# A change to a kernel

A Trainium2 kernel in Tile for eight cores. Each change is traced through the code before it is run; then its result is given, and at the end why.

## The inputs

From the reference program:

~~~python
kernel_name = 'mk_adaln_d1_jaxref_r8_7c14a1'
~~~

The reference program's inputs, by name, type and shape, before any split over the cores:

~~~text
L0_attn_x: bfloat16 [8, 512, 128]
L0_attn_A: bfloat16 [64, 64]
L0_attn_Bw: bfloat16 [64, 128]
L0_attn_Bb: bfloat16 [64]
L0_attn_Cw: bfloat16 [128, 64]
L0_attn_Cb: bfloat16 [128]
L0_attn_Dw: bfloat16 [128, 128]
L0_attn_Db: bfloat16 [128]
L0_attn_W_ih: bfloat16 [384, 128]
L0_attn_b_ih: bfloat16 [384]
L0_attn_W_hh: bfloat16 [384, 128]
L0_attn_b_hh: bfloat16 [384]
L0_attn_proj_w: bfloat16 [128, 128]
L0_attn_proj_b: bfloat16 [128]
L0_attn_gate_w: bfloat16 [2, 128]
L0_attn_gate_b: bfloat16 [2]
L0_ffn_gate_w: bfloat16 [8, 128]
L0_ffn_w1: bfloat16 [8, 128, 512]
L0_ffn_b1: bfloat16 [8, 512]
L0_ffn_w2: bfloat16 [8, 512, 128]
L0_ffn_b2: bfloat16 [8, 128]
L0_c: bfloat16 [8, 128]
L0_wmod: bfloat16 [128, 768]
~~~

## The kernel

This version passes the check below.

~~~python
from contextlib import ExitStack
from concourse import mybir
import concourse.bass as bass
from concourse.masks import make_identity
F32 = mybir.dt.float32
BF = mybir.dt.bfloat16
F16 = mybir.dt.float16
I32 = mybir.dt.int32
AF = mybir.ActivationFunctionType
ALU = mybir.AluOpType
AX = mybir.AxisListType
ET = mybir.EngineType
CORES = ("core_a", "core_b", "hbm")
T = 512
D = 128
NG = 12
WU = 56
C = 8
NJ = 32
TOL_G = 2.0 ** -3.5
TOL_S = 2.0 ** -4
def input_shard_spec():
    return {"L0_attn_x": (CORES, None, None), "L0_c": (CORES, None)}
def kernel(tc, ins, outs):
    nc = tc.nc
    out = outs[0]
    g = lambda n: ins["L0_attn_" + n]
    te, ve, se, gp, sy = nc.tensor, nc.vector, nc.scalar, nc.gpsimd, nc.sync
    with ExitStack() as ctx:
        cp = ctx.enter_context(tc.tile_pool(name="const", bufs=1))
        wk = ctx.enter_context(tc.tile_pool(name="work", bufs=2))
        pp = ctx.enter_context(tc.tile_pool(name="psum", bufs=1, space=bass.MemoryType.PSUM))
        def bank(tag, shape, dt=F32):
            return pp.tile(shape, dt, name=tag, tag=tag)
        def toks(i, off=0):
            lo = off + 256 * (i // 2) + i % 2
            return slice(lo, lo + 255, 2)
        def load(eng, name, shape, src):
            t = cp.tile(shape, BF, name=name)
            dst = t[:].rearrange("p (a b) d -> p a (b d)", b=2) if name == "x" else t[:]
            eng.dma_start(out=dst, in_=src)
            return t
        order = tc.manual_schedule(engines={ET.PE, ET.Activation, ET.DVE, ET.Pool})
        order.__enter__()
        zer = cp.tile([128, 4, 128], F16, name="zer")
        ve.memset(zer[:], 0.0)
        eps = cp.tile([128, 1], F32, name="eps")
        ve.memset(eps[:], 1e-5)
        x = load(sy, "x", [128, 4, D], ins["L0_attn_x"][0].rearrange("(a p b) d -> p a b d", p=128, b=2).rearrange("p a b d -> p a (b d)"))
        wmod = load(gp, "wmod", [128, 768], ins["L0_wmod"][:, :])
        wih = load(se, "wih", [128, 3, D], g("W_ih")[:, :].rearrange("(c p) d -> p c d", p=128))
        ccol = load(sy, "ccol", [128, 1], ins["L0_c"][0].unsqueeze(1))
        se.preload_act_table_set("natural_log_exp_and_others")
        whh = load(se, "whh", [128, 3, D], g("W_hh")[:, :].rearrange("(c p) d -> p c d", p=128))
        bih = load(sy, "bih", [1, 384], g("b_ih")[:].unsqueeze(0))
        bhh = load(sy, "bhh", [1, 384], g("b_hh")[:].unsqueeze(0))
        sBw = load(sy, "sBw", [64, D], g("Bw")[:, :])
        sA = load(sy, "sA", [64, 2, 64], g("A")[:, :].unsqueeze(1).to_broadcast([64, 2, 64]))
        bbr = load(sy, "bbr", [1, 2, 64], g("Bb")[:].unsqueeze(0).unsqueeze(0).to_broadcast([1, 2, 64]))
        idb = cp.tile([128, 128], BF, name="idb")
        make_identity(nc, idb[:])
        sDw = load(sy, "sDw", [128, D], g("Dw")[:, :])
        sPw = load(sy, "sPw", [128, D], g("proj_w")[:, :])
        sCw = load(sy, "sCw", [128, 2, 64], g("Cw")[:, :].unsqueeze(1).to_broadcast([128, 2, 64]))
        sgw = load(sy, "sgw", [2, D], g("gate_w")[:, :])
        cbr = load(sy, "cbr", [1, D], g("Cb")[:].unsqueeze(0))
        dbr = load(sy, "dbr", [1, D], g("Db")[:].unsqueeze(0))
        pbr = load(sy, "pbr", [1, D], g("proj_b")[:].unsqueeze(0))
        gbr = load(sy, "gbr", [1, 2], g("gate_b")[:].unsqueeze(0))
        fgw = load(sy, "fgw", [8, D], ins["L0_ffn_gate_w"][:, :])
        b1r = load(sy, "b1r", [32, D], ins["L0_ffn_b1"][:, :].rearrange("e (c p) -> (e c) p", p=128))
        b2r = load(sy, "b2r", [8, D], ins["L0_ffn_b2"][:, :])
        w2 = load(sy, "w2", [128, 32, D], ins["L0_ffn_w2"][:, :, :].rearrange("e (c p) h -> p (e c) h", p=128))
        w1 = load(sy, "w1", [128, 8, 512], ins["L0_ffn_w1"][:, :, :].rearrange("e h f -> h e f"))
        ones = cp.tile([1, D], BF, name="ones")
        gp.memset(ones[:], 1.0)
        half = cp.tile([1, 1], BF, name="half")
        gp.memset(half[:], 0.5)
        idh = cp.tile([128, 128], F16, name="idh")
        gp.tensor_copy(idh[:], idb[:])
        atb = cp.tile([128, 128], BF, name="atb")
        gp.memset(atb[:], 0.0)
        bxp = cp.tile([128, WU + 256], F16, name="bxp")
        G = [cp.tile([128, T + 2], F16, name=f"G{i}") for i in range(2)]
        for t_ in G:
            gp.memset(t_[:, 0:2], 0.0)
        GL = G[(NG - 1) % 2]
        INJ = cp.tile([128, 4, 4, 128], F16, name="INJ")
        nw = cp.tile([128, 192], F16, name="nw")
        idf = cp.tile([128, 128], F32, name="idf")
        w8 = cp.tile([128, 8], F32, name="w8")
        oneb = cp.tile([128, 1], BF, name="oneb")
        nid = nw[:, 64:192]
        gp.memset(nw[:], 0.0)
        gp.tensor_scalar(nid, idh[:], -1.0, None, ALU.mult)
        gp.tensor_copy(idf[:], idb[:])
        gp.memset(oneb[:], 1.0)
        zt = [[cp.tile([128, 130], F16, name=f"z{j}_{q}") for q in range(2)] for j in range(4)]
        hT = cp.tile([128, T], F16, name="hT")
        wihT = cp.tile([128, 3, D], BF, name="wihT")
        whhT = cp.tile([128, 3, D], BF, name="whhT")
        bwT = cp.tile([128, 64], BF, name="bwT")
        oW = cp.tile([128, 3, D], F16, name="oW")
        cwT, dwT, pwT = oW[:, 0, :], oW[:, 1, :], oW[:, 2, :]
        gwT = cp.tile([128, 2], BF, name="gwT")
        fb_ = cp.tile([128, 40], F32, name="fb_")
        fgT, b1T = fb_[:, 0:8], fb_[:, 8:40]
        modc = cp.tile([128, 4], F32, name="modc")
        bcol = cp.tile([128, 7], F32, name="bcol")
        gab = cp.tile([128, 2, D], F32, name="gab")
        gaB, gbB = gab[:, 0, :], gab[:, 1, :]
        gx = cp.tile([128, 4, 2], F32, name="gx")
        ybr = cp.tile([1, 2, D], F16, name="ybr")
        w2g = cp.tile([128, 32, D], BF, name="w2g")
        b2g = cp.tile([8, D], F16, name="b2g")
        S = cp.tile([128, 256], F16, name="S")
        Sw = cp.tile([128, NJ], F16, name="Sw")
        Shi = cp.tile([128, 256], BF, name="Shi")
        Slo = cp.tile([128, 256], BF, name="Slo")
        st = cp.tile([128, 4, 6], F32, name="st")
        mv = cp.tile([128, 4, 2], F32, name="mv")
        sd = cp.tile([128, 4], F32, name="sd")
        rs = cp.tile([128, 4], F32, name="rs")
        xn = cp.tile([128, 4, D], F16, name="xn")
        csb = cp.tile([128, 128], F16, name="csb")
        cc_ = cp.tile([128, 3], F32, name="cc_")
        def keep_clock(n, tag="X3"):
            warm = bank(tag, [128, 512])
            for _ in range(n):
                te.matmul(warm[:], zer[:, 0, :], zer[:].rearrange("p a b -> p (a b)"), start=True, stop=True)
        keep_clock(6)
        wtp = bank("ZA", [128, 3, D], BF)
        for k in range(3):
            te.transpose(wtp[:, k, :], wih[:, k, :], idb[:])
        keep_clock(1)
        wtq = bank("s0", [128, 3, D], BF)
        for k in range(3):
            te.transpose(wtq[:, k, :], whh[:, k, :], idb[:])
        keep_clock(1)
        for i in range(4):
            ve.bn_stats(st[:, i, :], x[:, i, :])
        ve.tensor_scalar(cc_[:, 0:1], ccol[:], -80.0, None, ALU.max)
        for i in range(4):
            ve.bn_aggr(mv[:, i, :], st[:, i, :])
        se.activation(cc_[:, 1:2], cc_[:, 0:1], AF.Exp, scale=-1.0)
        se.activation(sd[:], mv[:, :, 1], AF.Ln, bias=eps[:])
        ve.tensor_copy(wihT[:, 0:2, :], wtp[:, 0:2, :])
        ve.tensor_scalar(cc_[:, 1:2], cc_[:, 1:2], 1.0, None, ALU.add)
        ve.tensor_copy(wihT[:, 2, :], wtp[:, 2, :])
        ve.reciprocal(cc_[:, 2:3], cc_[:, 1:2])
        ve.tensor_scalar(csb[:], ccol[:].to_broadcast([128, 128]), cc_[:, 2:3], None, ALU.mult)
        se.activation(rs[:], sd[:], AF.Exp, scale=-0.5)
        se.preload_act_table_set("silu_and_others")
        mcp = bank("X0", [128, 16])
        for k, j in enumerate((1, 0, 4, 3)):
            te.matmul(mcp[:, k:k + 1], wmod[:, j * D:(j + 1) * D], csb[:, 0:1], start=True, stop=True)
        mbp = bank("X2", [128, 256])
        te.matmul(mbp[:, 0:128], csb[:], wmod[:, 256:384], start=True, stop=True)
        te.matmul(mbp[:, 128:256], csb[:], wmod[:, 640:768], start=True, stop=True)
        xtp = [bank(z_, [128, 256], F16) for z_ in ("ZB", "ZA")]
        for i in (3, 0, 1, 2):
            (gp if i == 3 else ve).tensor_scalar(xn[:, i, :], x[:, i, :], mv[:, i, 0:1], rs[:, i:i + 1], ALU.subtract, ALU.mult)
        for i in (0, 1, 2, 3):
            te.transpose(xtp[i // 2][:, i % 2 * D:(i % 2 + 1) * D], xn[:, i, :], idh[:])
        ve.tensor_scalar(modc[:, 0:4:2], mcp[:, 0:4:2], 1.0, None, ALU.add)
        ve.tensor_copy(modc[:, 1:4:2], mcp[:, 1:4:2])
        for j in range(4):
            for q in range(2):
                gp.memset(zt[j][q][:, 0:2], 0.0)
        for e in range(8):
            gp.memset(w8[:, e:e + 1], float(8 - e))
        mcq = bank("X1", [128, 16])
        one_, hf_ = ones[:, 0:1], half[:, 0:1]
        col = lambda row, q: row[:, q * D:(q + 1) * D]
        for k, (rows, wt) in enumerate((
                ((col(bih, 0), col(bhh, 0)), one_), ((col(bih, 1), col(bhh, 1)), one_), ((col(bih, 2),), one_),
                ((col(bhh, 2),), hf_), ((bbr[:].rearrange("o a b -> o (a b)"),), one_),
                ((col(bih, 0), col(bhh, 0)), hf_), ((col(bih, 1), col(bhh, 1)), hf_))):
            for m, row in enumerate(rows):
                te.matmul(mcq[:, k:k + 1], row, wt, start=m == 0, stop=m == len(rows) - 1)
        stp = bank("s1", [128, 128], BF)
        te.transpose(stp[:, 64:128], sBw[:], idb[0:64, 0:64])
        te.transpose(stp[:, 0:64], sA[:].rearrange("m a k -> m (a k)"), idb[0:64, 0:64])
        keep_clock(1)
        ile = lambda ap: ap.rearrange("d (q p) -> d p q", q=2)
        two = lambda ap: ap.rearrange("d (p q) -> d p q", q=2)
        ve.tensor_scalar(two(hT[:, 0:256]), ile(xtp[0][:]), modc[:, 0:1], modc[:, 1:2], ALU.mult, ALU.add)
        se.activation(two(hT[:, 256:512]), ile(xtp[1][:]), AF.Identity, bias=modc[:, 1:2], scale=modc[:, 0:1])
        se.copy(whhT[:, 0:2, :], wtq[:, 0:2, :])
        se.copy(bcol[:], mcq[:, 0:7])
        ve.tensor_copy(bwT[:], stp[:, 64:128])
        ve.tensor_copy(atb[0:64, 0:64], stp[0:64, 0:64])
        ve.tensor_copy(atb[64:128, 64:128], stp[64:128, 0:64])
        ve.tensor_scalar(whhT[:, 2, :], wtq[:, 2, :], 0.5, None, ALU.mult)
        for j in range(3):
            gp.tensor_copy(INJ[:, j, 0, :], bcol[:, 3:4].to_broadcast([128, 128]))
        sg = cp.tile([128, 256], F32, name="sg")
        ab = cp.tile([128, 256], F32, name="ab")
        mbs = cp.tile([128, 256], F32, name="mbs")
        state = [None]
        step_no = [-WU]
        live = {}
        last = []
        def ssm_pe():
            s = step_no[0]
            if s >= C:
                return
            if "ssm" not in live:
                live["ssm"] = bank("s1", [128, 2, NJ])
            p = live["ssm"][:, s % 2, :]
            i0 = WU + s
            te.matmul(p, idh[:], bxp[:, i0:i0 + 8 * (NJ - 1) + 1:8], start=True, stop=state[0] is None)
            if state[0] is not None:
                te.matmul(p, atb[:], state[0], start=False, stop=True)
            live["p"] = p
        def ssm_act():
            s = step_no[0]
            if s >= C:
                return
            step_no[0] += 1
            if s >= 0:
                o = S[:, s:s + 8 * (NJ - 1) + 1:8]
            elif s == -1:
                o = Sw[:]
            else:
                o = wk.tile([128, NJ], F16, name="ss")[:]
            last.append(se.activation(o, live["p"], AF.Silu))
            state[0] = o
        first = cp.tile([128, 2, 4, 128], F16, name="first")
        X = {}
        Z = [bank(z_, [128, 4, 128]) for z_ in ("ZA", "ZB")]
        U = {}
        NU = 4 * NG
        def unit(u):
            if u not in U:
                j = u % 4
                U[u] = {q: wk.tile([128, 128], F16, name=f"{q}{j}")[:] for q in ("tr", "tz", "zc", "pm", "nn")}
                U[u]["z"] = zt[j][(u // 4) % 2]
                if u < 4:
                    U[u]["tr"], U[u]["tz"] = first[:, 0, u, :], first[:, 1, u, :]
            return U[u]
        def zr(u, q):
            return Z[(u + 1 + q) % 2][:, 2 * ((u % 4) // 2) + q, :]
        def pe_inj(u):
            if 4 <= u < NU:
                if u % 4 not in X:
                    X[u % 4] = bank(f"X{u % 4}", [128, 2, 128])
                te.matmul(X[u % 4][:], idh[:], INJ[:, u % 4, 0:2, :], start=True, stop=False, skip_group_check=True)
        def keep_warm(u, n):
            for _ in range(n):
                te.matmul(X[u % 4][:], zer[:, 0, :], zer[:, 0:2, :], start=False, stop=False, skip_group_check=True)
        def pe_w(u):
            if 4 <= u < NU:
                k, j = u // 4, u % 4
                hp = G[(k - 1) % 2][:, 128 * j + 1:128 * j + 129]
                te.matmul(X[j][:, 1, :], whhT[:, 0, :], hp, start=False, stop=False, skip_group_check=True)
                te.matmul(X[j][:, 0, :], whhT[:, 2, :], hp, start=False, stop=True, skip_group_check=True)
        def pe_wz(u):
            if 4 <= u < NU:
                k, j = u // 4, u % 4
                hp = G[(k - 1) % 2][:, 128 * j + 1:128 * j + 129]
                te.matmul(zr(u, 0), idh[:], INJ[:, j, 2, :], start=True, stop=False, skip_group_check=True)
                te.matmul(zr(u, 0), whhT[:, 1, :], hp, start=False, stop=True, skip_group_check=True)
        def act_r(u):
            if 4 <= u < NU:
                j, t_ = u % 4, unit(u)
                se.activation(t_["tr"], X[j][:, 1, :], AF.Tanh, scale=0.5)
        def act_z(u):
            if 4 <= u < NU:
                j, t_ = u % 4, unit(u)
                se.activation(t_["tz"], zr(u, 0), AF.Tanh, scale=0.5)
        def pool_zc(u):
            if 0 <= u < NU:
                gp.tensor_scalar(unit(u)["zc"], unit(u)["tz"], -0.5, 0.5, ALU.mult, ALU.add)
        def pool_zz(u):
            if 0 <= u < NU:
                gp.tensor_scalar(unit(u)["z"][:, 2:130], unit(u)["tz"], 0.5, 0.5, ALU.mult, ALU.add)
        def dve_pm(u):
            if 4 <= u < NU:
                j, t_ = u % 4, unit(u)
                ve.scalar_tensor_tensor(t_["pm"], t_["tr"], 1.0, X[j][:, 0, :], ALU.add, ALU.mult)
            elif u < 4:
                ve.tensor_scalar(unit(u)["pm"], unit(u)["tr"], 1.0, bcol[:, 3:4], ALU.add, ALU.mult)
        def pe_injn(u):
            if 0 <= u < NU:
                te.matmul(zr(u, 1), idh[:], INJ[:, u % 4, 3, :], start=True, stop=False, skip_group_check=True)
        def pe_pm(u):
            if 0 <= u < NU:
                te.matmul(zr(u, 1), idh[:], unit(u)["pm"], start=False, stop=True, skip_group_check=True)
        def act_n(u):
            if 0 <= u < NU:
                last.append(se.activation(unit(u)["nn"], zr(u, 1), AF.Tanh))
        def dve_b(u):
            if 0 <= u:
                t_, lo = unit(u), 128 * (u % 4)
                ve.tensor_tensor(G[(u // 4) % 2][:, lo + 2:lo + 130], t_["zc"], t_["nn"], ALU.mult)
        def dve_scan(u):
            if 0 <= u:
                g_ = G[(u // 4) % 2][:, 128 * (u % 4) + 1:128 * (u % 4) + 130]
                ve.tensor_tensor_scan(g_, unit(u)["z"][:, 1:130], g_, 0.0, ALU.mult, ALU.add)
        flag = cp.tile([1, 1], I32, name="flag")
        def okays():
            ve.tensor_scalar(okb[:], okt[:], 1.0, None, ALU.is_le)
        def decide():
            tot = bank("X1", [1, 1])
            for q in range(3):
                live["tot"] = te.matmul(tot[:], okb[:, q:q + 1], oneb[:], start=q == 0, stop=q == 2)
            last.append(se.copy(flag[:], tot[:]))
        extra = {}
        def later(n, f):
            extra.setdefault(n, []).append(f)
        gt = cp.tile([128, 4, 2], F32, name="gt")
        cpb = cp.tile([1, 2, D], F32, name="cpb")
        def prep(n):
            if n == 2:
                tw = live["tw"] = bank("s0", [128, 512], BF)
                te.transpose(tw[:, 384:386], sgw[:], idb[0:2, 0:2])
                te.transpose(tw[:, 0:128], sCw[:].rearrange("f a s -> f (a s)"), idb[:])
                gp.tensor_scalar(sg[:], mbs[:], 0.0, 2.0, ALU.is_ge, ALU.mult)
            elif n == 3:
                te.transpose(live["tw"][:, 128:256], sDw[:], idb[:])
                te.transpose(live["tw"][:, 256:384], sPw[:], idb[:])
                te.transpose(live["tw"][:, 386:394], fgw[:], idb[0:8, 0:8])
                te.transpose(live["tw"][:, 394:426], b1r[:], idb[0:32, 0:32])
            elif n == 4:
                ve.tensor_copy(gwT[:], live["tw"][:, 384:386])
                gp.tensor_scalar(sg[:], sg[:], -1.0, None, ALU.add)
            elif n == 7:
                gp.tensor_tensor(ab[:], mbs[:], sg[:], ALU.mult)
            elif n == 6:
                ve.tensor_copy(fb_[:], live["tw"][:, 386:426])
            elif n == 9:
                gp.tensor_scalar(ab[:], ab[:], 0.25, None, ALU.max)
            elif n == 12:
                gp.tensor_tensor(gab[:].rearrange("p a d -> p (a d)"), ab[:], sg[:], ALU.mult)
            elif 14 <= n < 17:
                q = n - 14
                ve.tensor_tensor(oW[:, q, :], live["tw"][:, q * D:(q + 1) * D], gaB, ALU.mult)
                if n == 16:
                    gp.tensor_tensor(cpb[:, 0, :], cbr[:], dbr[:], ALU.add)
            elif n == 18:
                p = live["gp"] = bank("s0", [128, 4, 2])
                te.matmul(p[:], ones[:], gbr[:].unsqueeze(1).to_broadcast([1, 4, 2]), start=True, stop=False, skip_group_check=True)
                for i in range(4):
                    te.matmul(p[:, i, :], hT[:, toks(i)], gwT[:], start=False, stop=True, skip_group_check=True)
                gp.tensor_copy(cpb[:, 1, :], pbr[:])
            elif n == 19:
                se.activation(gt[:], live["gp"][:], AF.Tanh, scale=0.5)
            elif n == 20:
                ve.tensor_scalar(gx[:], gt[:], 0.5, 0.5, ALU.mult, ALU.add)
                gp.tensor_tensor(ybr[:, 0, :], cpb[:, 0, :], gab[0:1, 0, :], ALU.mult)
            elif n == 22:
                gp.tensor_tensor(ybr[:, 1, :], cpb[:, 1, :], gab[0:1, 0, :], ALU.mult)
            elif n == 24:
                gp.tensor_tensor(b2g[:], b2r[:], gab[0:8, 1, :], ALU.mult)
            elif n in (26, 28, 30):
                y0_part((n - 26) // 2)
        def after(later_, earlier):
            for e_ in earlier:
                tc.add_manual_dep(later_.ins, e_.ins.name, mybir.DependencyInfo(
                    mybir.DependencyClass.NoSync, mybir.DependencyReason.DATA), reason="table order")
        okt = cp.tile([128, 3], F32, name="okt")
        okb = cp.tile([128, 3], BF, name="okb")
        junk = cp.tile([128, 256], F16, name="junk")
        def seams():
            dsp = bank("s1", [128, NJ])
            te.matmul(dsp[:], idh[:], Sw[:], start=True, stop=False, skip_group_check=True)
            te.matmul(dsp[:, 1:NJ], nid, S[:, 7:8 * (NJ - 1):8], start=False, stop=False, skip_group_check=True)
            te.matmul(dsp[:, 0:1], nw[:, 0:128], S[:, 255:256], start=False, stop=True, skip_group_check=True)
            se.activation(junk[:, 0:NJ], dsp[:], AF.Square, scale=1.0 / TOL_S, accum_out=okt[:, 2:3])
        def change(h):
            a_, b_ = G[(NG - 2) % 2], G[(NG - 1) % 2]
            p = live.setdefault("chg", None) or bank("X0", [128, T])
            live["chg"] = p
            sl = slice(2 + 256 * h, 258 + 256 * h)
            te.matmul(p[:, 256 * h:256 * h + 256], idh[:], a_[:, sl], start=True, stop=False, skip_group_check=True)
            te.matmul(p[:, 256 * h:256 * h + 256], nid, b_[:, sl], start=False, stop=True, skip_group_check=True)
        def measure(h):
            se.activation(junk[:], live["chg"][:, 256 * h:256 * h + 256], AF.Square, scale=1.0 / TOL_G, accum_out=okt[:, h:h + 1])
        x1 = cp.tile([128, 4, D], F32, name="x1")
        t1s = cp.tile([128, 4, D], F32, name="t1s")
        def y0_bias(hf):
            return te.matmul(live["y"][hf][:], ones[:], ybr[:, 0:1, :].to_broadcast([1, 2, D]), start=True, stop=False, skip_group_check=True)
        def y0_tok(i):
            te.matmul(live["y"][i // 2][:, i % 2, :], hT[:, toks(i)], dwT, start=False, stop=False, skip_group_check=True)
        def y0_part(k):
            if k == 0:
                live["y"] = [bank("s0", [128, 2, D])]
                y0_bias(0)
            else:
                y0_tok(k - 1)
        def y1_half(hf, parts):
            if hf == 1:
                live["y"].append(bank("s1", [128, 2, D]))
                y0_bias(1)
                y0_tok(2)
                y0_tok(3)
            rows = slice(64 * hf, 64 * hf + 64)
            for q in range(2):
                for p_ in parts:
                    te.matmul(live["y"][hf][:, q, :], p_[rows, q:256:2], oW[rows, 0, :], start=False, stop=p_ is parts[-1], skip_group_check=True)
        def y1_scale(i):
            ys = wk.tile([128, D], F32, name="ys")
            se.mul(ys[:], live["y"][i // 2][:, i % 2, :], gx[:, i, 0:1])
            live["t1s"] = gp.tensor_tensor(t1s[:, i, :], ys[:], x[:, i, :], ALU.add)
        def idle(n):
            if "idle" not in live:
                live["idle"] = bank("X2", [128, T])
            for _ in range(n):
                te.matmul(live["idle"][:, 0:256], zer[:, 0, :], zer[:, 0:2, :], start=True, stop=True)
        def y2_bias():
            y2 = bank("X3", [128, 4, D])
            b = te.matmul(y2[:], ones[:], ybr[:, 1:2, :].to_broadcast([1, 4, D]), start=True, stop=False, skip_group_check=True)
            after(b, [live["tot"]])
            live["y2b"] = b
            return y2
        def sp():
            if "sp" not in live and step_no[0] < C:
                live["sp"] = True
                ssm_pe()
        def sa():
            if live.pop("sp", None):
                ssm_act()
        gin = {k: bank(b_, [128, 2, 256]) for k, b_ in enumerate(("X1", "X3", "X0"))}
        def gate_in(k, h):
            te.matmul(gin[k][:, h, :], wihT[:, k, :], hT[:, 256 * h:256 * h + 256], start=True, stop=True)
        def first_gate(q, h):
            se.activation(first[:, q, 2 * h:2 * h + 2, :], gin[q][:, h, :].rearrange("p (s t) -> p s t", s=2),
                          AF.Tanh, scale=0.5, bias=bcol[:, 5 + q:6 + q])
        def inj_n(h):
            ve.tensor_scalar(INJ[:, 2 * h:2 * h + 2, 3, :], gin[2][:, h, :].rearrange("p (s t) -> p s t", s=2),
                             bcol[:, 2:3], None, ALU.add)
        def inj_rz(q):
            se.activation(INJ[:, :, 1 + q, :], gin[q][:].rearrange("p h (s t) -> p (h s) t", s=2),
                          AF.Identity, bias=bcol[:, q:q + 1])
        bp = bank("s0", [128, WU + 256])
        gate_in(0, 0)
        gate_in(2, 0)
        gate_in(1, 0)
        first_gate(0, 0)
        inj_n(0)
        first_gate(1, 0)
        keep_clock(1, "s1")
        gate_in(0, 1)
        gate_in(2, 1)
        pe_injn(0)
        pe_injn(1)
        dve_pm(0)
        dve_pm(1)
        pe_pm(0)
        pe_pm(1)
        gate_in(1, 1)
        ve.tensor_scalar(unit(0)["zc"], unit(0)["tz"], -0.5, 0.5, ALU.mult, ALU.add)
        inj_n(1)
        pool_zz(0)
        pool_zc(1)
        pool_zz(1)
        gp.tensor_copy(INJ[:, 3, 0, :], bcol[:, 3:4].to_broadcast([128, 128]))
        te.matmul(bp[:], bbr[:].rearrange("o a b -> o (a b)"), one_.to_broadcast([1, WU + 256]), start=True, stop=False, skip_group_check=True)
        te.matmul(bp[0:64, WU:], bwT[:], hT[:, 0:256], start=False, stop=True, skip_group_check=True)
        te.matmul(bp[64:128, :], bwT[:], hT[:, 256 - WU:512], start=False, stop=True, skip_group_check=True)
        te.matmul(bp[0:64, 0:WU], zer[:, 0, 0:64], zer[:, 0, 0:WU], start=True, stop=True, skip_group_check=True)
        keep_clock(1, "s1")
        first_gate(0, 1)
        act_n(0)
        act_n(1)
        first_gate(1, 1)
        inj_rz(0)
        for n in range(NU):
            if n == NU - 2:
                okays()
            odd = n % 2 == 1
            if not odd and n > 0:
                sp()
                sa()
            act_r(n + 3)
            pe_wz(n + 3)
            if n > 0:
                pe_injn(n + 2)
            if odd:
                sp()
            dve_b(n)
            if n == 0:
                pe_injn(2)
            dve_pm(n + 2)
            if odd:
                sa()
            pe_pm(n + 2)
            if n >= 2:
                pe_inj(n + 4)
            prep(n)
            dve_scan(n)
            pool_zc(n + 2)
            act_z(n + 3)
            pool_zz(n + 2)
            if not odd and n > 0:
                sp()
                sa()
            act_n(n + 2)
            if n == 0:
                inj_rz(1)
                se.copy(bxp[:], bp[:])
            if n == 1:
                se.copy(mbs[:], mbp[:])
            if n < 2:
                pe_inj(n + 4)
            if n < 4:
                keep_warm(n + 4, 2)
            pe_w(n + 4)
            if n == NU - 2:
                decide()
            for f in extra.get(n, []):
                f()
            if step_no[0] == C and "sp" not in live:
                step_no[0] += 1
                seams()
                y1_half(0, [S])
                live["end"] = [lambda: y1_half(1, [S])] + [lambda i=i: y1_scale(i) for i in range(4)]
            elif live.get("end"):
                live["end"].pop(0)()
            if n >= NU - 4:
                idle(2)
            if n == 4 * (NG - 1) - 2:
                change(0)
                measure(0)
            if n == 4 * (NG - 1) - 1:
                change(1)
                measure(1)
        assert step_no[0] > C
        for f in live["end"]:
            f()
        y2 = y2_bias()
        idle(2)
        order.__exit__(None, None, None)
        xn2 = cp.tile([128, 4, D], F32, name="xn2")
        h2f = cp.tile([128, T], F32, name="h2f")
        h2b = cp.tile([128, T], BF, name="h2b")
        selw = cp.tile([128, 4, 8], F32, name="selw")
        sel16 = cp.tile([128, 4, 8], F16, name="sel16")
        acc = cp.tile([128, 4, D], F32, name="acc")
        mine = cp.tile([128, 4, D], BF, name="mine")
        every = [cp.tile([128, 8, 256], BF, name=f"every{q}") for q in range(2)]
        s2 = cp.tile([128, 4, 6], F32, name="s2")
        m2 = cp.tile([128, 4, 2], F32, name="m2")
        d2 = cp.tile([128, 4], F32, name="d2")
        r2 = cp.tile([128, 4], F32, name="r2")
        rot = [0]
        def ubank(shape, dt=F32):
            rot[0] += 1
            return bank(("X0", "X1", "X2", "s0", "s1", "X3")[rot[0] % 6], shape, dt)
        def fuse():
            mark = se.copy(junk[0:1, 0:1], GL[0:1, T + 1:T + 2])
            table = se.preload_act_table_set("natural_log_exp_and_others")
            after(table, [mark])
            for i in range(4):
                te.matmul(y2[:, i, :], GL[:, toks(i, 2)], pwT, start=False, stop=True, skip_group_check=True)
            warm = bank("s1", [128, T])
            for _ in range(6):
                te.matmul(warm[:], zer[:, 0, :], zer[:].rearrange("p a b -> p (a b)"), start=True, stop=True)
            h2p = [bank(z_, [128, 256]) for z_ in ("ZA", "ZB")]
            for hf in range(2):
                hh = slice(2 * hf, 2 * hf + 2)
                for i in (2 * hf, 2 * hf + 1):
                    ve.scalar_tensor_tensor(x1[:, i, :], y2[:, i, :], gx[:, i, 1:2], t1s[:, i, :], ALU.mult, ALU.add)
                for i in (2 * hf, 2 * hf + 1):
                    ve.bn_stats(s2[:, i, :], x1[:, i, :])
                for i in (2 * hf, 2 * hf + 1):
                    ve.bn_aggr(m2[:, i, :], s2[:, i, :])
                ln = se.activation(d2[:, hh], m2[:, hh, 1], AF.Ln, bias=eps[:])
                after(ln, [table])
                se.activation(r2[:, hh], d2[:, hh], AF.Exp, scale=-0.5)
            for hf in range(2):
                for q in range(2):
                    i = 2 * hf + q
                    ve.tensor_scalar(xn2[:, i, :], x1[:, i, :], m2[:, i, 0:1], r2[:, i:i + 1], ALU.subtract, ALU.mult)
                    te.transpose(h2p[hf][:, q * D:(q + 1) * D], xn2[:, i, :], idf[:])
                sl = slice(hf * 256, hf * 256 + 256)
                se.activation(h2b[:, sl], h2p[hf][:], AF.Identity, bias=modc[:, 3:4], scale=modc[:, 2:3])
                se.activation(h2f[:, sl], h2p[hf][:], AF.Identity, bias=modc[:, 3:4], scale=modc[:, 2:3])
        def gating():
            t8 = lambda nm: cp.tile([128, 4, 8], F32, name=nm)
            t1_ = lambda nm: cp.tile([128, 4], F32, name=nm)
            bc = lambda v: v[:].unsqueeze(2).to_broadcast([128, 4, 8])
            lp = ubank([128, 4, 8])
            for i in range(4):
                te.matmul(lp[:, i, :], h2f[:, i * D:(i + 1) * D], fgT, start=True, stop=True)
            mx, sm, ew, em = (t1_(q) for q in ("mx", "sm", "ew", "em"))
            dl, ex, eq, oh = (t8(q) for q in ("dl", "ex", "eq", "oh"))
            ve.tensor_reduce(mx[:], lp[:], AX.X, ALU.max)
            ve.tensor_tensor(dl[:], lp[:], bc(mx), ALU.subtract)
            se.activation(ex[:], dl[:], AF.Exp)
            ve.scalar_tensor_tensor(eq[:], dl[:], 0.0, w8[:].unsqueeze(1).to_broadcast([128, 4, 8]), ALU.is_ge, ALU.mult)
            ve.tensor_reduce(em[:], eq[:], AX.X, ALU.max)
            ve.tensor_tensor(oh[:], eq[:], bc(em), ALU.is_equal)
            ve.tensor_reduce(sm[:], ex[:], AX.X, ALU.add)
            ve.reciprocal(ew[:], sm[:])
            ve.tensor_tensor(selw[:], oh[:], bc(ew), ALU.mult)
            ve.tensor_copy(sel16[:], selw[:])
        swT = cp.tile([8, T], F16, name="swT")
        def bias_2():
            swp = ubank([8, T], F16)
            for i in range(4):
                te.transpose(swp[:, i * D:(i + 1) * D], sel16[:, i, :], idh[:])
            se.copy(swT[:], swp[:])
        def bias_2b():
            b2p = ubank([128, 4, D])
            for i in range(4):
                te.matmul(b2p[:, i, :], swT[:, i * D:(i + 1) * D], b2g[:], start=True, stop=True)
            ve.tensor_tensor(acc[:], b2p[:], acc[:], ALU.add)
        def up(e, i0, ni, on_dve):
            hid = wk.tile([128, 4, D * ni], BF, name=f"hid{ni}", bufs=2)
            for c in range(4):
                u = ubank([128, D * ni])
                te.matmul(u[:], w1[:, e, c * D:(c + 1) * D], h2b[:, i0 * D:(i0 + ni) * D], start=True, stop=True)
                col = b1T[:, 4 * e + c:4 * e + c + 1]
                if c in on_dve:
                    ve.tensor_scalar(hid[:, c, :], u[:], col, 0.0, ALU.add, ALU.max)
                else:
                    se.activation(hid[:, c, :], u[:], AF.Relu, bias=col)
            return e, i0, ni, hid
        flip = [0]
        def down(e, i0, ni, hid):
            flip[0] ^= 1
            o = bank(("ZA", "ZB")[flip[0]], [128, ni, D])
            for q in range(ni):
                for c in range(4):
                    te.matmul(o[:, q, :], hid[:, c, q * D:(q + 1) * D], w2g[:, 4 * e + c, :], start=c == 0, stop=c == 3)
            return e, i0, ni, o
        def add(e, i0, ni, o):
            dst = mine if e == 7 else acc
            src = x1 if e == 0 else acc
            for q in range(ni):
                i = i0 + q
                ve.scalar_tensor_tensor(dst[:, i, :], o[:, q, :], selw[:, i, e:e + 1], src[:, i, :], ALU.mult, ALU.add)
        def send(hf):
            with tc.collective(replica_groups=[list(range(8))], shared_outs=[every[hf][:]], sems=1) as cc:
                (recv,) = cc.sems
                cc.remote_dma_broadcast_einops(every[hf][:], mine[:, 2 * hf:2 * hf + 2, :].rearrange("p n d -> p (n d)"),
                                               remote_sem=recv, repeat="R p f -> S p R f")
                cc.wait_inc(recv, 16, acquire=[every[hf][:]])
            sy.dma_start(out=out[:, hf * 256:hf * 256 + 256, :].rearrange("r (p n) d -> p r (n d)", p=128),
                         in_=every[hf][:])
        fr = nc.values_load(flag[0:1, 0:1], min_val=0, max_val=384)
        with tc.If(fr < 384):
            fb = cp
            bxf = fb.tile([64, T], F32, name="bxf")
            pb = bank("s0", [64, T])
            te.matmul(pb[:], bwT[:], hT[:], start=True, stop=True)
            ve.tensor_scalar(bxf[:], pb[:], bcol[0:64, 4:5], None, ALU.add)
            atf = fb.tile([64, 64], F32, name="atf")
            ve.tensor_copy(atf[:], atb[0:64, 0:64])
            wf = fb.tile([128, 3, D], F32, name="wf")
            ve.tensor_copy(wf[:], whhT[:])
            IC = fb.tile([128, 4, T], F16, name="IC")
            for q in range(4):
                ve.tensor_copy(IC[:, q, :].rearrange("p (s t) -> p s t", s=4), INJ[:, :, q, :])
            hs = fb.tile([64, 1], F32, name="hs")
            ve.memset(hs[:], 0.0)
            hr = fb.tile([128, 1], F32, name="hr")
            ve.memset(hr[:], 0.0)
            Sf = fb.tile([64, T], F32, name="Sf")
            with tc.For_i(0, T) as t:
                at = bass.ds(t, 1)
                cin = fb.tile([128, 4], F32, name="cin")
                ve.tensor_copy(cin[:], IC[:, :, at].rearrange("p a o -> p (a o)"))
                bx1 = fb.tile([64, 1], F32, name="bx1")
                ve.tensor_copy(bx1[:], bxf[:, at])
                pu = bank("s1", [64, 1])
                te.matmul(pu[:], atf[:], hs[:], start=True, stop=True)
                pg = bank("ZA", [128, 4])
                for k in range(3):
                    te.matmul(pg[:, k:k + 1], wf[:, k, :], hr[:], start=True, stop=True)
                se.activation(hs[:], pu[:], AF.Silu, bias=bx1[:])
                ve.tensor_copy(Sf[:, at], hs[:])
                pre = fb.tile([128, 3], F32, name="pre")
                ve.tensor_tensor(pre[:, 0:1], pg[:, 0:1], cin[:, 1:2], ALU.add)
                ve.tensor_tensor(pre[:, 1:2], pg[:, 1:2], cin[:, 2:3], ALU.add)
                ve.tensor_tensor(pre[:, 2:3], pg[:, 2:3], cin[:, 0:1], ALU.add)
                tg = fb.tile([128, 2], F32, name="tg")
                se.activation(tg[:], pre[:, 0:2], AF.Tanh, scale=0.5)
                nv = fb.tile([128, 1], F32, name="nv")
                ve.scalar_tensor_tensor(nv[:], tg[:, 0:1], 1.0, pre[:, 2:3], ALU.add, ALU.mult)
                nt = fb.tile([128, 1], F32, name="nt")
                se.activation(nt[:], nv[:], AF.Tanh, bias=cin[:, 3:4])
                zz = fb.tile([128, 1], F32, name="zz")
                ve.tensor_scalar(zz[:], tg[:, 1:2], 0.5, 0.5, ALU.mult, ALU.add)
                df = fb.tile([128, 1], F32, name="df")
                ve.tensor_tensor(df[:], hr[:], nt[:], ALU.subtract)
                ve.scalar_tensor_tensor(hr[:], df[:], zz[:], nt[:], ALU.mult, ALU.add)
                ve.tensor_copy(GL[:, bass.ds(t + 2, 1)], hr[:])
            fhi = fb.tile([64, T], BF, name="fhi")
            ve.tensor_copy(fhi[:], Sf[:])
            flo = fb.tile([64, T], BF, name="flo")
            ve.tensor_tensor(flo[:], Sf[:], fhi[:], ALU.subtract)
            for o, i_ in ((Shi, fhi), (Slo, flo)):
                ve.tensor_copy(o[0:64, :], i_[:, 0:256])
                sy.dma_start(out=o[64:128, :], in_=i_[:, 256:512])
            live["y"] = [bank("s0", [128, 2, D])]
            y0_bias(0)
            y0_tok(0)
            y0_tok(1)
            for hf in range(2):
                y1_half(hf, [Shi, Slo])
            for i in range(4):
                y1_scale(i)
        order = tc.manual_schedule(engines={ET.PE, ET.Activation, ET.DVE, ET.Pool})
        order.__enter__()
        fuse()
        for e in range(8):
            after(gp.tensor_tensor(w2g[:, 4 * e:4 * e + 4, :], w2[:, 4 * e:4 * e + 4, :],
                                   gbB.unsqueeze(1).to_broadcast([128, 4, D]), ALU.mult), [live["t1s"]])
        steps = [(0, 0, 2, (0, 1)), (0, 2, 2, (1,))] + [(e, 0, 4, (2,)) for e in range(1, 6)] + [
            (6, 0, 2, (2,)), (7, 0, 2, (1, 3)), (6, 2, 2, (2,)), (7, 2, 2, (1, 3))]
        hids, outs_ = [], []
        for k, st_ in enumerate(steps):
            hids.append(up(*st_))
            if k == 0:
                gating()
            if k >= 1:
                outs_.append(down(*hids[k - 1]))
                if k == 2:
                    bias_2()
                if k == 3:
                    bias_2b()
                add(*outs_[k - 1])
                if steps[k - 1][:2] == (7, 0):
                    order.__exit__(None, None, None)
                    send(0)
                    order = tc.manual_schedule(engines={ET.PE, ET.Activation, ET.DVE, ET.Pool})
                    order.__enter__()
        add(*down(*hids[-1]))
        order.__exit__(None, None, None)
        send(1)
~~~

## The check

Each version is built for the chip and then run in the instruction-level simulator with its race detector on. The run must end, and the outputs must be finite and agree with the reference within bounds. A version can fail by a data race, a semaphore race, a deadlock, NaN or inf, wrong values, a read of memory that it has not written, or a refusal by the build. The simulator fills memory that was never written with NaN and refuses most reads of bytes that still belong to an earlier tile. Tile gives a tile its slot at its first write; tiles of one tag take their slots in the order in which the code first writes them, while other ready work may be reordered; a deadlock over slots is found when the kernel is built. The race detector takes semaphore waits and drains, with what follows from them, as order. Queue order serves between TensorE's matmuls and transposes, except in the row-tile case below; on another engine it does not order a compute instruction's write after an earlier compute instruction's read, whatever the distance. It also counts as data races, when nothing orders them, two engines on one PSUM bank and 32-partition quadrant, reads included; two matmuls from different row tiles of one tiling mode into one bank and quadrant; and two Pool instructions in which different Q7 cores both read or both write the same 16 partitions, the cores being counted from each operand's start partition. A wait on an engine's compute instruction covers its earlier compute instructions. Most reads of SBUF or PSUM bytes last written under another tensor's name are refused, padding included.

## Change 1, to the kernel above

~~~diff
--- before.py
+++ after.py
@@ -14,7 +14,7 @@
 T = 512
 D = 128
 NG = 12
-WU = 56
+WU = 52
 C = 8
 NJ = 32
 TOL_G = 2.0 ** -3.5
@@ -312,11 +312,12 @@
         gt = cp.tile([128, 4, 2], F32, name="gt")
         cpb = cp.tile([1, 2, D], F32, name="cpb")
         def prep(n):
+            if n == 4:
+                gp.tensor_scalar(sg[:], mbs[:], 0.0, 2.0, ALU.is_ge, ALU.mult)
             if n == 2:
                 tw = live["tw"] = bank("s0", [128, 512], BF)
                 te.transpose(tw[:, 384:386], sgw[:], idb[0:2, 0:2])
                 te.transpose(tw[:, 0:128], sCw[:].rearrange("f a s -> f (a s)"), idb[:])
-                gp.tensor_scalar(sg[:], mbs[:], 0.0, 2.0, ALU.is_ge, ALU.mult)
             elif n == 3:
                 te.transpose(live["tw"][:, 128:256], sDw[:], idb[:])
                 te.transpose(live["tw"][:, 256:384], sPw[:], idb[:])
@@ -324,37 +325,38 @@
                 te.transpose(live["tw"][:, 394:426], b1r[:], idb[0:32, 0:32])
             elif n == 4:
                 ve.tensor_copy(gwT[:], live["tw"][:, 384:386])
+            elif n == 7:
                 gp.tensor_scalar(sg[:], sg[:], -1.0, None, ALU.add)
-            elif n == 7:
+            elif n == 10:
                 gp.tensor_tensor(ab[:], mbs[:], sg[:], ALU.mult)
             elif n == 6:
                 ve.tensor_copy(fb_[:], live["tw"][:, 386:426])
-            elif n == 9:
+            elif n == 12:
                 gp.tensor_scalar(ab[:], ab[:], 0.25, None, ALU.max)
-            elif n == 12:
+            elif n == 15:
                 gp.tensor_tensor(gab[:].rearrange("p a d -> p (a d)"), ab[:], sg[:], ALU.mult)
-            elif 14 <= n < 17:
-                q = n - 14
+            elif n in (17, 19, 21):
+                q = (n - 17) // 2
                 ve.tensor_tensor(oW[:, q, :], live["tw"][:, q * D:(q + 1) * D], gaB, ALU.mult)
-                if n == 16:
+                if n == 17:
                     gp.tensor_tensor(cpb[:, 0, :], cbr[:], dbr[:], ALU.add)
-            elif n == 18:
+            elif n == 22:
                 p = live["gp"] = bank("s0", [128, 4, 2])
                 te.matmul(p[:], ones[:], gbr[:].unsqueeze(1).to_broadcast([1, 4, 2]), start=True, stop=False, skip_group_check=True)
                 for i in range(4):
                     te.matmul(p[:, i, :], hT[:, toks(i)], gwT[:], start=False, stop=True, skip_group_check=True)
                 gp.tensor_copy(cpb[:, 1, :], pbr[:])
-            elif n == 19:
+            elif n == 23:
                 se.activation(gt[:], live["gp"][:], AF.Tanh, scale=0.5)
-            elif n == 20:
+            elif n == 24:
                 ve.tensor_scalar(gx[:], gt[:], 0.5, 0.5, ALU.mult, ALU.add)
                 gp.tensor_tensor(ybr[:, 0, :], cpb[:, 0, :], gab[0:1, 0, :], ALU.mult)
-            elif n == 22:
+            elif n == 26:
                 gp.tensor_tensor(ybr[:, 1, :], cpb[:, 1, :], gab[0:1, 0, :], ALU.mult)
-            elif n == 24:
+            elif n == 28:
                 gp.tensor_tensor(b2g[:], b2r[:], gab[0:8, 1, :], ALU.mult)
-            elif n in (26, 28, 30):
-                y0_part((n - 26) // 2)
+            elif n in (30, 31, 32):
+                y0_part(n - 30)
         def after(later_, earlier):
             for e_ in earlier:
                 tc.add_manual_dep(later_.ins, e_.ins.name, mybir.DependencyInfo(
@@ -430,8 +432,8 @@
         def inj_n(h):
             ve.tensor_scalar(INJ[:, 2 * h:2 * h + 2, 3, :], gin[2][:, h, :].rearrange("p (s t) -> p s t", s=2),
                              bcol[:, 2:3], None, ALU.add)
-        def inj_rz(q):
-            se.activation(INJ[:, :, 1 + q, :], gin[q][:].rearrange("p h (s t) -> p (h s) t", s=2),
+        def inj_rz(q, h):
+            se.activation(INJ[:, 2 * h:2 * h + 2, 1 + q, :], gin[q][:, h, :].rearrange("p (s t) -> p s t", s=2),
                           AF.Identity, bias=bcol[:, q:q + 1])
         bp = bank("s0", [128, WU + 256])
         gate_in(0, 0)
@@ -465,27 +467,32 @@
         act_n(0)
         act_n(1)
         first_gate(1, 1)
-        inj_rz(0)
+        inj_rz(0, 0)
         for n in range(NU):
-            if n == NU - 2:
+            if n == NU - 3:
                 okays()
             odd = n % 2 == 1
-            if not odd and n > 0:
+            if not odd and n > 1:
                 sp()
                 sa()
-            act_r(n + 3)
-            pe_wz(n + 3)
-            if n > 0:
+            if n != 1:
+                act_r(n + 3)
+                pe_wz(n + 3)
+            if n > 1:
                 pe_injn(n + 2)
-            if odd:
+            if odd and n > 1:
                 sp()
             dve_b(n)
-            if n == 0:
-                pe_injn(2)
+            if n <= 1:
+                pe_injn(n + 2)
             dve_pm(n + 2)
             if odd:
                 sa()
             pe_pm(n + 2)
+            if n == 1:
+                pe_wz(4)
+                act_n(3)
+                act_r(4)
             if n >= 2:
                 pe_inj(n + 4)
             prep(n)
@@ -493,21 +500,25 @@
             pool_zc(n + 2)
             act_z(n + 3)
             pool_zz(n + 2)
-            if not odd and n > 0:
+            if not odd and n > 1:
                 sp()
                 sa()
-            act_n(n + 2)
+            if n != 1:
+                act_n(n + 2)
             if n == 0:
-                inj_rz(1)
+                inj_rz(1, 0)
+            if n == 1:
+                inj_rz(0, 1)
                 se.copy(bxp[:], bp[:])
-            if n == 1:
+                inj_rz(1, 1)
+            if n == 3:
                 se.copy(mbs[:], mbp[:])
             if n < 2:
                 pe_inj(n + 4)
             if n < 4:
                 keep_warm(n + 4, 2)
             pe_w(n + 4)
-            if n == NU - 2:
+            if n == NU - 3:
                 decide()
             for f in extra.get(n, []):
                 f()
@@ -519,7 +530,7 @@
             elif live.get("end"):
                 live["end"].pop(0)()
             if n >= NU - 4:
-                idle(2)
+                idle(2 if n < NU - 1 else 1)
             if n == 4 * (NG - 1) - 2:
                 change(0)
                 measure(0)
@@ -530,7 +541,6 @@
         for f in live["end"]:
             f()
         y2 = y2_bias()
-        idle(2)
         order.__exit__(None, None, None)
         xn2 = cp.tile([128, 4, D], F32, name="xn2")
         h2f = cp.tile([128, T], F32, name="h2f")
@@ -557,26 +567,28 @@
             warm = bank("s1", [128, T])
             for _ in range(6):
                 te.matmul(warm[:], zer[:, 0, :], zer[:].rearrange("p a b -> p (a b)"), start=True, stop=True)
-            h2p = [bank(z_, [128, 256]) for z_ in ("ZA", "ZB")]
-            for hf in range(2):
-                hh = slice(2 * hf, 2 * hf + 2)
-                for i in (2 * hf, 2 * hf + 1):
-                    ve.scalar_tensor_tensor(x1[:, i, :], y2[:, i, :], gx[:, i, 1:2], t1s[:, i, :], ALU.mult, ALU.add)
-                for i in (2 * hf, 2 * hf + 1):
-                    ve.bn_stats(s2[:, i, :], x1[:, i, :])
-                for i in (2 * hf, 2 * hf + 1):
-                    ve.bn_aggr(m2[:, i, :], s2[:, i, :])
-                ln = se.activation(d2[:, hh], m2[:, hh, 1], AF.Ln, bias=eps[:])
-                after(ln, [table])
-                se.activation(r2[:, hh], d2[:, hh], AF.Exp, scale=-0.5)
-            for hf in range(2):
-                for q in range(2):
-                    i = 2 * hf + q
-                    ve.tensor_scalar(xn2[:, i, :], x1[:, i, :], m2[:, i, 0:1], r2[:, i:i + 1], ALU.subtract, ALU.mult)
-                    te.transpose(h2p[hf][:, q * D:(q + 1) * D], xn2[:, i, :], idf[:])
-                sl = slice(hf * 256, hf * 256 + 256)
-                se.activation(h2b[:, sl], h2p[hf][:], AF.Identity, bias=modc[:, 3:4], scale=modc[:, 2:3])
-                se.activation(h2f[:, sl], h2p[hf][:], AF.Identity, bias=modc[:, 3:4], scale=modc[:, 2:3])
+            return table
+        h2p = []
+        def skip(i):
+            ve.scalar_tensor_tensor(x1[:, i, :], y2[:, i, :], gx[:, i, 1:2], t1s[:, i, :], ALU.mult, ALU.add)
+        def stats(hf, table):
+            hh = slice(2 * hf, 2 * hf + 2)
+            for i in (2 * hf, 2 * hf + 1):
+                ve.bn_stats(s2[:, i, :], x1[:, i, :])
+            for i in (2 * hf, 2 * hf + 1):
+                ve.bn_aggr(m2[:, i, :], s2[:, i, :])
+            ln = se.activation(d2[:, hh], m2[:, hh, 1], AF.Ln, bias=eps[:])
+            after(ln, [table])
+            se.activation(r2[:, hh], d2[:, hh], AF.Exp, scale=-0.5)
+        def normed(hf):
+            h2p.append(bank(("ZA", "ZB")[hf], [128, 256]))
+            for q in range(2):
+                i = 2 * hf + q
+                ve.tensor_scalar(xn2[:, i, :], x1[:, i, :], m2[:, i, 0:1], r2[:, i:i + 1], ALU.subtract, ALU.mult)
+                te.transpose(h2p[hf][:, q * D:(q + 1) * D], xn2[:, i, :], idf[:])
+            modulate(hf, h2b)
+        def modulate(hf, dst):
+            se.activation(dst[:, hf * 256:hf * 256 + 256], h2p[hf][:], AF.Identity, bias=modc[:, 3:4], scale=modc[:, 2:3])
         def gating():
             t8 = lambda nm: cp.tile([128, 4, 8], F32, name=nm)
             t1_ = lambda nm: cp.tile([128, 4], F32, name=nm)
@@ -705,16 +717,26 @@
                 y1_scale(i)
         order = tc.manual_schedule(engines={ET.PE, ET.Activation, ET.DVE, ET.Pool})
         order.__enter__()
-        fuse()
+        table = fuse()
+        skip(0)
+        skip(1)
+        stats(0, table)
+        skip(2)
+        skip(3)
+        normed(0)
+        stats(1, table)
         for e in range(8):
             after(gp.tensor_tensor(w2g[:, 4 * e:4 * e + 4, :], w2[:, 4 * e:4 * e + 4, :],
                                    gbB.unsqueeze(1).to_broadcast([128, 4, D]), ALU.mult), [live["t1s"]])
-        steps = [(0, 0, 2, (0, 1)), (0, 2, 2, (1,))] + [(e, 0, 4, (2,)) for e in range(1, 6)] + [
+        steps = [(0, 0, 2, (1,)), (0, 2, 2, (1,))] + [(e, 0, 4, (2,)) for e in range(1, 6)] + [
             (6, 0, 2, (2,)), (7, 0, 2, (1, 3)), (6, 2, 2, (2,)), (7, 2, 2, (1, 3))]
         hids, outs_ = [], []
         for k, st_ in enumerate(steps):
             hids.append(up(*st_))
             if k == 0:
+                normed(1)
+                for hf in range(2):
+                    modulate(hf, h2f)
                 gating()
             if k >= 1:
                 outs_.append(down(*hids[k - 1]))
~~~

### Trace

1. Hunks in the diff's order.
   - `WU` 56→52: the shapes of `bp` (s0) and `bxp`, the slices of `hT`, and the start of `step_no`.
   - `prep`: the chain `sg`, `ab`, `gab` moves from n=2..12 to n=4..15. The `oW` products move to 17, 19, 21, the gate logits to 22, and `gx`, `ybr`, `b2g` and `y0_part` to 24..32. Bank s0 is concerned.
   - `inj_rz(q)` becomes `inj_rz(q, h)`, on halves of `INJ`. It reads `gin` in X1 and X3.
   - Main loop: `okays`/`decide` move to NU-3. Trip n=1 loses its SSM step and gets `pe_wz(4)`, `act_n(3)` and `act_r(4)` after `pe_pm(3)`. `se.copy(bxp[:], bp[:])` moves to n=1, and `se.copy(mbs[:], mbp[:])` from n=1 to n=3.
   - `idle` is trimmed at the end (X2).
   - `fuse` is split into `skip`, `stats`, `normed` and `modulate`. Banks ZA and ZB and tiles `h2b`, `h2f` are concerned.
   - `steps[0]` gives DVE one column block fewer.

2. `WU`=52. `bp` is [128, 308] F32, 1232 bytes, within a 2 KiB bank. The second matmul takes `hT[:, 256 - WU:512]` = 204:512, which is 308 columns, equal to `bp[64:128, :]`. The last SSM read starts at i0=52+7=59 and ends at 59+248=307, inside 308. Shapes and bounds close.

3. SSM count: 52+8=60 steps are needed. Trip n=1 calls `sa()` with no "sp", so `live.pop("sp", None)` returns None and nothing is issued. From n=2, each even trip makes two steps and each odd trip one, so n=2..41 gives 20×3=60. `step_no[0] == C` holds at the end of n=41, where `seams()` and `y1_half(0)` run. The five entries of `live["end"]` pop at n=42..46. `assert step_no[0] > C` holds, and the loop over the rest is empty. The first step, at n=2, reads `bxp`, copied at n=1. Closed.

4. `okays` at n=45 reads all of `okt`. Column 2 comes from `seams` at n=41, column 0 from `measure(0)` at n=42 and column 1 from `measure(1)` at n=43. `decide` takes X1 at n=45. The last reader of `X[1]` is `dve_pm(45)`, called at n=43, so every earlier access precedes it. Closed.

5. `inj_rz` halves. `pe_inj(4)` at n=0 and `pe_inj(5)` at n=1 read `INJ[:, 0..1, 0:2, :]`, written by `inj_rz(0, 0)` before the loop. `pe_inj(6)` at n=2 needs j=2, written by `inj_rz(0, 1)` at n=1. `pe_wz(4)` at n=1 needs row 2 of j=0, from `inj_rz(1, 0)` at n=0. `pe_wz(6)` at n=3 needs the other half, from `inj_rz(1, 1)` at n=1. All are written first.

6. Do the moved reads leave each bank before its next tile is written? The pool has `bufs=1`, so a new tile of a tag waits for every accessor of the previous one.
   - X0: `gin[2]` is last read by `inj_n(1)` before the loop. `pe_inj(4)` takes X0 at n=0. Closed.
   - X1: `gin[0]` is last read by `inj_rz(0, 1)` at n=1, which precedes `if n < 2: pe_inj(n + 4)` = `pe_inj(5)`. Closed.
   - X3: `gin[1]` is last read at n=1. `pe_inj(7)` takes X3 at n=3. Closed.
   - s0: `bp` is last read at n=1. `tw` takes s0 at n=2. Closed.
   - X2: `mbp = bank("X2", [128, 256])` is now last read by `se.copy(mbs[:], mbp[:])` at n=3. `if n >= 2: pe_inj(n + 4)` runs `pe_inj(6)` at n=2, where `X[u % 4] = bank(f"X{u % 4}", ...)` is a new tile of tag X2, first written by that matmul. The order is inverted.

7. Can the copy still run before `pe_inj(6)`? `tc.manual_schedule` names PE, Activation, DVE and Pool and encloses the loop, so each of those engines keeps the written order.
   - PE at n=2 reaches `te.matmul(X[2][:], idh[:], INJ[:, 2, 0:2, :], ...)`, which waits for the slot held by `mbp`.
   - `mbp` is released only after the ACT copy at n=3.
   - Before that copy, ACT has the second `sa()` of n=2. It reads `live["p"]`, whose `ssm_pe` matmuls follow `pe_inj(6)` on PE.
   - At n=3 ACT also has `act_r(6)`, which reads `X[2][:, 1, :]`, written by `pe_w(6)` at n=2, again behind `pe_inj(6)`.
   The chain is PE `pe_inj(6)` → ACT copy of `mbs` → ACT `sa()` and `act_r(6)` → PE matmuls behind `pe_inj(6)`. It is a cycle.

8. Could the two tiles have different slots? X2 has one slot, and PSUM has eight banks per partition, as the Trainium skill's page on PSUM states. The tags ZA, ZB, X0..X3, s0 and s1 use all eight. No hunk moves `mbp` or renames the tag. In the passing code the copy ran at n=1, before `pe_inj(6)`, so the wait was met; two trips later it is not.

9. Remaining `prep` places. `sg` at n=4 reads `mbs`, copied at n=3 in code order. The chain 4, 7, 10, 12, 15 is ordered, and `gaB` is ready for `oW` at 17. `tw` is last read at n=21, and `live["gp"]` takes s0 at n=22. It is read at 23, and `y0_part(0)` takes s0 at 30. `y1_half(0)` at 41 follows. No second inversion.

10. The tail. `normed(0)` writes `h2b[:, 0:256]` before `up(0, 0, 2, ...)`. `normed(1)` writes the other half before `up(0, 2, 2, ...)`. Both `modulate(hf, h2f)` calls precede `gating()`, which reads `h2f`, and precede the first `down`, which takes ZB. Operands and engines are as before. Closed.

11. Ranking. The only fault found is the X2 slot cycle at n=2, certain under the fixed engine order and met when the schedule is built. It is no race or stale read, since the slot wait stops the overwriting matmul. The forecast is a deadlock between `pe_inj(6)` on PE and the late copy of `mbp` on ACT.

Verdict before the run: it deadlocks (chance of passing: 3 in 100).

### Result

The version deadlocked.

~~~text
concourse.bass_interp.DeadlockException: Deadlock detected!
Tile X2_446 (needed by I-447, InstMatmult from kernel.py::248) is waiting for a slot of tag 'X2' (without tag= or offset=, a tile's tag is its name) of pool 'psum' (bufs=1); all of that tag's slots are held by X2_258.
If the tiles on a line above must be live at the same time, raise bufs= for their tag or give some of them another tag.
Core 0, ins I-449, InstMatmult from kernel.py::319 deadlocked waiting for instruction I-447, InstMatmult from kernel.py::248 to start in instruction I-449
Core 0, ins I-450, InstMatmult from kernel.py::320 deadlocked waiting for instruction I-449, InstMatmult from kernel.py::319 to start in instruction I-450
Core 0, ins I-455, InstMatmult from kernel.py::212 deadlocked waiting for instruction I-450, InstMatmult from kernel.py::320 to start in instruction I-455
Core 0, ins I-456, InstMatmult from kernel.py::214 deadlocked waiting for instruction I-455, InstMatmult from kernel.py::212 to start in instruction I-456
Core 0, ins I-458, InstActivation from kernel.py::227 deadlocked waiting for instruction I-456, InstMatmult from kernel.py::214 to complete in instruction I-458
Core 0, ins I-459, InstActivation from kernel.py::292 deadlocked waiting for instruction I-458, InstActivation from kernel.py::227 to start in instruction I-459
Core 0, ins I-460, InstMatmult from kernel.py::251 deadlocked waiting for instruction I-456, InstMatmult from kernel.py::214 to start in instruction I-460
Core 0, ins I-460, InstMatmult from kernel.py::251 deadlocked waiting for instruction I-447, InstMatmult from kernel.py::248 to start in instruction I-460
Core 0, ins I-461, InstMatmult from kernel.py::251 deadlocked waiting for instruction I-460, InstMatmult from kernel.py::251 to start in instruction I-461
Core 0, ins I-462, InstMatmult from kernel.py::256 deadlocked waiting for instruction I-461, InstMatmult from concourse/kernel
~~~

## Trying a fix

Steps 6 and 7 found this fault: X2_258 is `mbp`, X2_446 the X tile first written by I-447 in `pe_inj(6)`, and I-458 the blocked `ssm_act` activation ahead of the `mbs` copy on the Activation queue. The copy must precede trip 2's `pe_inj(6)`; the end of trip 1 does.

~~~diff
--- before.py
+++ after.py
@@ -512,5 +512,5 @@
                 se.copy(bxp[:], bp[:])
                 inj_rz(1, 1)
-            if n == 3:
+            if n == 1:
                 se.copy(mbs[:], mbp[:])
             if n < 2:
~~~

At trip 1 the copy waits only for the early `mbp` matmuls and Activation work whose inputs PE issues before `pe_inj(6)`, so X2 is free in time. `sg` still reads `mbs` at n=4. X1, s0 and X3 are released before their next tiles at trips 1, 2 and 3. The remaining risk is a second fault hidden by the build stop, in the later `prep` places or the split tail; a recount of the banks shows none. Chance of passing: 88 in 100.

The patched version passed the check.

The run confirms that the order now closes in the build and that the check passes; the patched version was not run on a chip. The patch cures the fault and adds no other order. It gives up the delay of the `mbs` copy, one line of the change, and keeps the later `prep` places. The copy has to run before `pe_inj(6)`, but by the slot rule it need not be written before it: a place in trip 2 ahead of the second `sa()` also precedes the blocked Activation work, though no run tried it. No run tested each of the other hunks alone.

## Why change 1 failed

In a pool with `bufs=1`, a new tile of a tag gets its slot at its first write, and only after every accessor of the old tile; `tc.manual_schedule` keeps the written order on PE and Activation. Both rules come from how Tile allocates and orders. Before the change, the copy of `mbp` stood at trip 1, ahead of the first write of `X[2]` and of all Activation work that depends on it. Change 1 put it at trip 3, behind Activation work that waits for PE matmuls queued after that write.

On a chip. The build stops while the instructions are being ordered, so no program exists and nothing reaches a chip.

The trace in hindsight. Steps 6 and 7 decided it, and the message and the passing run bear them out. Two side remarks are false, and neither bears on X2. Step 5 gives all of `INJ[:, 0..1, 0:2, :]` to `inj_rz(0, 0)`, which writes only row 1; row 0 comes from `gp.tensor_copy(INJ[:, j, 0, :], ...)`, also before the loop. The same holds for j=2, which the step gives to `inj_rz(0, 1)` alone. Step 10 says that the engines are as before, but `steps[0]` moves block c=0 of `up(0, 0, 2, ...)` from DVE to Activation, as step 1 noted. The counts recompute: 60 SSM steps over n=2..41 at three per pair of trips, `bp` 308 columns or 1232 bytes, and eight PSUM tags on eight banks. The failing result alone settles only X2. The other hunks remain in the patched version, whose pass supports, in the simulator, the closing of steps 2 to 5, 9 and 10 and of the other banks in step 6.

To carry over. When a copy out of a tile in a one-slot pool is moved later under a manual schedule, check that neither its inputs nor any work ahead of it on its own engine depends on the first write of the next tile of that tag. A place in the code before that write is enough, but not required.
